# Token block with half-kept gated, shared and routed branches, then normalisation

A Trainium2 kernel in raw Bass, and a series of changes to it. Each change is traced through the code, then its result is given.

The kernel takes 2048 tokens in four blocks of 512, and each block walks `STEPS`, a list of matrix products cut into numbered weight granules. In the first block Scalar or GpSimd writes the high part of each raw granule and GpSimd subtracts to get the low part; the sync engine stores both in `split_w`, and later blocks reload them into the six-slot ring `w`. Tensor's `product` forms a partial product from three F32R matmuls into the PSUM banks. For the gated branch a 31-bit search finds one threshold per token: Vector counts two token tiles and Scalar two, under the semaphores `search` and `counted`, and `mask` then drops everything below it. Each engine walks the granules in its own queue, and semaphore counts supply the order between engines.

## The inputs

The reference program's inputs, by name, type and shape:

~~~text
L0_attn_x: float32 [4, 512, 1024]
L0_attn_w_gate: float32 [2752, 1024]
L0_attn_w_up: float32 [2752, 1024]
L0_attn_w_down: float32 [1024, 2752]
L0_ffn_gate_w: float32 [1024, 8]
L0_ffn_up_w: float32 [1024, 2048]
L0_ffn_down_w: float32 [2048, 1024]
L0_ffn_fc1_w: float32 [1024, 512]
L0_ffn_fc2_w: float32 [512, 1024]
L0_ffn_expert_w: float32 [512, 512]
L0_ffn_ln_gamma: float32 [1024]
L0_ffn_ln_beta: float32 [1024]
~~~

## The kernel

This version passes the check below. Parts that the changes do not touch are left out, as marked.

~~~python
from contextlib import ExitStack
import numpy as np
import concourse.bass as bass
from concourse import mybir
F32 = mybir.dt.float32
F32R = mybir.dt.float32r
I32 = mybir.dt.int32
U8 = mybir.dt.uint8
BF16 = mybir.dt.bfloat16
I16 = mybir.dt.int16
ALU = mybir.AluOpType
ACT = mybir.ActivationFunctionType
AX = mybir.AxisListType
P = 128
N = 512
TOKENS, HID = 2048, 1024
GATED, SHARED, LATENT, EXPERTS = 2752, 2048, 512, 8
KEPT = GATED - GATED // 2
EPS = 1e-5
TILES = N // P
BLOCKS = TOKENS // N
HK = HID // P
LK = LATENT // P
GK = -(-GATED // P)
LAST = GATED - (GK - 1) * P
PAD = P - LAST
assert PAD == LAST
GC = -(-GATED // N)
TAIL = GATED - (GC - 1) * N
SC = SHARED // N
RING = 6
RAW = 4
LAG = 4
BITS = 31
STEPS = [(("gate", c), HK) for c in range(GC)]
# ... lines 36 to 40 left out
GROUPS = [GC - 2, GC - 1, *range(GC - 2)]
CHUNKS = [c for g in GROUPS for c in range(4 * g, min(4 * g + 4, GK))]
START, END, SET = {}, {}, {}
# ... lines 44 to 47 left out
GRANULES = _m
ENDS = sorted(END.values())
INNER = GRANULES - len(STEPS)
TURN_AFTER = [5, 9, 13, 17]
AHEAD = 4
TURN_LEAD = 5
FILLED, USE = {}, {}
USES = [0] * 8
def _fill(key, bank):
    FILLED[key] = len(FILLED)
    USE[key] = (bank, USES[bank])
    USES[bank] += 1
# ... lines 60 to 75 left out
FILLS = len(FILLED)
FIRST = [("token", 0), ("token", 1), ("weights", 0), ("token", 2), ("token", 3), ("weights", 1)]
# ... lines 78 to 81 left out
FIRST_FILLS = _m
FIRST_USES = [2, 2, 2, 2, 2, 2, 2, 2]
def filled(b, key):
    left_out = 2 * TILES if b == BLOCKS - 1 and key[:2] == ("out", 1) else 0
    return FIRST_FILLS + b * FILLS + FILLED[key] + 1 - left_out
def emptied(b, key):
    bank, use = USE[key]
    return bank, 1 + FIRST_USES[bank] + b * USES[bank] + use + 1
def released(b, m):
    return b * INNER + sum(1 for x in range(m + 1) if x not in ENDS)
UP0, OUT0, OUT1 = START[("up", 0)], START[("out", 0)], START[("out", 1)]
HIGH_FROM = {"latent": 0, "hidden": LK, "turn": LK + SC * TILES, "token": LK + SC * TILES + GK}
HIGHS = LK + SC * TILES + GK + 2 * TILES
def highs(b, kind, n):
    return 2 * TILES + b * HIGHS + HIGH_FROM[kind] + n
READ_AT = {END[name] + LAG: name for name, _ in STEPS if name[0] in ("gate", "latent", "routed", "shared")}
READ_UP_AT = {END[("up", g)] + (2 if g == GROUPS[-1] else LAG): ("up", g) for g in range(GC - 1)}
NV = TILES // 2
NS = TILES - NV
VECTOR_TILES, SCALAR_TILES = range(NV), range(NV, TILES)
SEARCH_AT = {END[("gate", GC - 1)] + LAG + 1: 0}
while len(SEARCH_AT) < BITS:
    _last = max(SEARCH_AT)
    SEARCH_AT[_last + 3 + (len(SEARCH_AT) % 2 if len(SEARCH_AT) >= BITS // 2 else 0)] = len(SEARCH_AT)
SEARCH_FROM, SEARCH_END = min(SEARCH_AT), max(SEARCH_AT) + 3
MASK_AT = {max(SEARCH_END + 1 + i, END[("up", g)] + LAG + 1 if g < GC - 1 else 0): g
           for i, g in enumerate(GROUPS[:-1])}
MASK_AT[OUT0 + 3] = GROUPS[-1]
GATED_AT = {OUT0 - TURN_LEAD + c: c for c in range(GK)}
TURNED_AT = {OUT0 - TURN_LEAD + 3 + c: c for c in range(AHEAD)}
TURNED_AT.update({OUT0 + c: c for c in range(AHEAD, GK)})
assert len(GATED_AT) == GK and len(MASK_AT) == GC
READ_HIDDEN_AT = {END[("hidden", i)] + LAG: ("hidden", i) for i in range(SC)}
HIDDEN_AT = {END[("hidden", i)] + LAG + 1 + 2 * t: (i, t) for i in range(SC) for t in range(TILES)}
GPSIMD_HI = list(range(SEARCH_FROM, OUT0))
NORM_AT = [OUT0 + 6 + 3 * t for t in range(TILES)]
TOKENS_AT = [OUT0 + 20, OUT0 + 21, OUT1 + 10, OUT1 + 14]
RESIDUAL_LOAD = [UP0 + 2, UP0 + 3, NORM_AT[0] + 3, NORM_AT[1] + 3]
TOKENS_LOAD = [OUT0 + 14, OUT0 + 15, OUT1 + 7, OUT1 + 11]
def scalar_his(m):
    return sum(1 for x in range(m + 1) if x not in GPSIMD_HI)
def granule_read(eng, granule_used, bank_filled, b, m):
    if m in ENDS:
        name = next(s for s in END if END[s] == m)
        eng.wait_ge(bank_filled, filled(b, (*name, TILES - 1)))
    else:
        eng.wait_ge(granule_used, released(b, m))
def slot_loads(b, m):
    g = b * GRANULES + m
    return 16 * len(range(GRANULES + (g - GRANULES) % RING, g + 1, RING))
MAG_STEPS = (GC - 1) + 4
def searched(k):
    return 1 + k * (3 + NV)
SEARCHES = searched(BITS) + TILES + 4
def program(nc, x, w_gate, w_up, w_down, up_w, down_w, fc1_w, expert_w, fc2_w, gamma, beta, routed_w, y):
    ctx = ExitStack()
    with ctx:
        def sb(name, shape, dt):
            return ctx.enter_context(nc.sbuf_tensor(name, shape, dt))
        def over(name, shape, dt, offset):
            return nc.alloc_sbuf_tensor_at(name, shape, dt, offset=offset)
        def sem(name):
            return ctx.enter_context(nc.semaphore(name))
        split_w = nc.dram_tensor("split_w", (GRANULES, P, 2, N), F32, kind="Internal").ap()
        size = GK * TILES * P * 4
# ... lines 147 to 164 left out
        tok = [sb(f"tok{i}", [P, HK, N], F32R) for i in range(2)]
        raw = sb("raw", [P, RAW, N], F32)
        w = sb("w", [P, RING, 2, N], F32R)
        positive = sb("positive", [P, GK, TILES, P], U8)
        gamma_all = sb("gamma_all", [P, HID], F32)
        beta_all = sb("beta_all", [P, HID], F32)
        ident = sb("ident", [P, P], F32)
        junk_v = sb("junk_v", [P, GK, P], BF16)
        junk_s = sb("junk_s", [P, GK, P], U8)
        thr = sb("thr", [P, TILES], F32)
        cand = sb("cand", [P, TILES], F32)
        cnt = sb("cnt", [P, TILES], F32)
        step = sb("step", [P, TILES], F32)
        taken = sb("taken", [P, TILES], I32)
        extra = sb("extra", [P, TILES], F32)
        most = sb("most", [P, 32], F32)
        most_t = sb("most_t", [P, 32], F32)
        ties = sb("ties", [P, 1], I32)
        neg = sb("neg", [P, TILES], F32)
        top = sb("top", [P, TILES, 8], F32)
        route = sb("route", [P, TILES], F32)
        stats = sb("stats", [P, TILES, 2, 6], F32)
        mv = sb("mv", [P, TILES, 2], F32)
        var = sb("var", [P, TILES], F32)
        std = sb("std", [P, TILES], F32)
        rstd = sb("rstd", [P, TILES], F32)
        banks = [ctx.enter_context(nc.psum_tensor(f"bank{i}", [P, N], F32)) for i in range(8)]
# ... lines 192 to 244 left out
        def split_slot_free(eng, m):
            eng.wait_ge(raw_loaded[m % RAW], 16 * (m // RAW + 1))
            if m >= RING:
                granule_read(eng, granule_used, bank_filled, 0, m - RING)
                eng.wait_ge(split_stored[m % RING], 16 * (m // RING))
        def rows_of(t):
            return rows[:, t % 2, :]
        block = ctx.enter_context(nc.Block())
        @block.sync
        def _(sp):
            def load_raw(m):
                src, width = source(m)
                if m == START[("routed", 0)]:
                    sp.wait_ge(routed_stored, 32)
                sp.dma_start(raw[:, m % RAW, 0:width], src).then_inc(raw_loaded[m % RAW], 16)
            def store_split(m):
                width = source(m)[1]
                sp.dma_start(split_w[m, :, :, 0:width],
                             w[:, m % RING, :, 0:width].bitcast(F32)).then_inc(split_stored[m % RING], 16)
            def load_split(g):
                m, r = g % GRANULES, g % RING
                width = source(m)[1]
                sp.dma_start(w[:, r, :, 0:width].bitcast(F32), split_w[m, :, :, 0:width]).then_inc(split_loaded[r], 16)
            def load_rows(b, t):
                sp.dma_start(rows_of(t), x[(b * TILES + t) * P:(b * TILES + t + 1) * P, :])\
                  .then_inc(rows_loaded[t % 2], 16)
            def store(b, i, t):
                s = slice(i * N, (i + 1) * N)
                bank, value = emptied(b, ("out", i, t))
                sp.wait_ge(bank_emptied[bank], value)
                sp.dma_start(y[(b * TILES + t) * P:(b * TILES + t + 1) * P, s], acc[:, t, s]).then_inc(stored, 16)
            for t in range(2):
                load_rows(0, t)
            for k in range(LK):
                sp.dma_start(expert_raw[:, k, :], expert_w[k * P:(k + 1) * P, :]).then_inc(first_loaded[k], 16)
                sp.dma_start(fc2_raw[:, k, :], fc2_w[k * P:(k + 1) * P, :]).then_inc(first_loaded[k], 16)
            for t in range(2, TILES):
                sp.wait_ge(bank_filled, FIRST_AT[("token", t - 2)] + 2)
                load_rows(0, t)
            for m in range(RAW):
                load_raw(m)
            sp.dma_start(gamma_all[:, :], gamma.to_broadcast([P, HID])).then_inc(consts_loaded, 16)
            sp.dma_start(beta_all[:, :], beta.to_broadcast([P, HID])).then_inc(consts_loaded, 16)
            for h in range(2):
                s = slice(h * N, (h + 1) * N)
                for t in range(LK):
                    sp.wait_ge(bank_emptied[4 + t], 2 + h)
                sp.dma_start(routed_w[:, s].rearrange("(k p) n -> p k n", p=P), acc[:, :, s]).then_inc(routed_stored, 16)
            for b in range(BLOCKS):
                for m in range(GRANULES):
                    if b == 0:
                        sp.wait_ge(lo_ready, m + 1)
                        if m + RAW < GRANULES:
                            load_raw(m + RAW)
                        store_split(m)
                    if b * GRANULES + m + RING in range(GRANULES, BLOCKS * GRANULES):
                        granule_read(sp, granule_used, bank_filled, b, m)
                        if b == 0:
                            sp.wait_ge(split_stored[m % RING], 16 * (m // RING + 1))
                        load_split(b * GRANULES + m + RING)
                    for t in range(TILES):
                        if m == RESIDUAL_LOAD[t]:
                            if t < 2:
                                sp.wait_ge(bank_filled, filled(b, ("routed", 1, TILES - 1)))
                            else:
                                sp.wait_ge(apply_step, b * 4 * TILES + 4 * (t - 1))
                            load_rows(b, t)
                        if m == OUT1 + LAG + 2 + t:
                            store(b, 0, t)
                        if m == TOKENS_LOAD[t] and b + 1 < BLOCKS:
                            if t < 2:
                                sp.wait_ge(apply_step, b * 4 * TILES + 4 * (t + 3))
                            else:
                                sp.wait_ge(bank_filled, filled(b, ("token", t - 2, 1)))
                            load_rows(b + 1, t)
                for t in range(TILES):
                    store(b, 1, t)
            sp.wait_ge(stored, 16 * (2 * TILES * BLOCKS + 1))
        @block.gpsimd
        def _(pool):
            pool.memset(ident[:, :], 0.0).then_inc(ident_ready, 1)
            pool.wait_ge(ident_ready, 1)
            pool.affine_select(out=ident[:, :], in_=ident[:, :], compare_op=ALU.not_equal, fill=1.0,
                               base=0, pattern=[[-1, P]], channel_multiplier=1).then_inc(ident_ready, 1)
            for h in range(2):
                for k in range(LK):
                    if h == 0:
                        pool.wait_ge(first_hi, 2 * k + 1)
                        pool.tensor_tensor(expert[1][:, k, :], expert_raw[:, k, :], expert[0][:, k, :],
                                           ALU.subtract).then_inc(first_lo, 1)
                        pool.wait_ge(first_hi, 2 * k + 2)
                    s = slice(h * N, (h + 1) * N)
                    pool.tensor_tensor(fc2[1][:, k, s], fc2_raw[:, k, s], fc2[0][:, k, s],
                                       ALU.subtract).then_inc(first_lo, 1)
            for b in range(BLOCKS):
                for m in range(GRANULES):
                    width = source(m)[1]
                    r = m % RING
                    words, hi, lo = raw[:, m % RAW, 0:width], w[:, r, 0, 0:width], w[:, r, 1, 0:width]
                    if b == 0:
                        if m in GPSIMD_HI:
                            split_slot_free(pool, m)
                            pool.tensor_scalar(hi, words, 1.0, 1.0, ALU.mult, ALU.mult).then_inc(gpsimd_hi, 1)
                            pool.wait_ge(gpsimd_hi, GPSIMD_HI.index(m) + 1)
                        else:
                            pool.wait_ge(hi_ready, scalar_his(m))
                        pool.tensor_tensor(lo, words, hi, ALU.subtract).then_inc(lo_ready, 1)
                    if m in HIDDEN_AT:
                        i, t = HIDDEN_AT[m]
                        pool.wait_ge(operand_hi, highs(b, "hidden", i * TILES + t + 1))
                        n = i % 2 * TILES + t
                        pool.tensor_tensor(squares[:, n, :], squares[:, n, :], squares[:, n, :],
                                           ALU.mult).then_inc(squared, 1)
                    if m in GATED_AT:
                        c = CHUNKS[GATED_AT[m]]
                        pool.wait_ge(masked, (b * GC + GROUPS.index(c // 4) + 1) * TILES)
                        if c == GK - 1:
                            pool.tensor_tensor(prod[:, c, :, LAST:P], prod[:, c, :, 0:LAST], mag[:, c, :, 0:LAST],
                                               ALU.mult).then_inc(doubled, 1)
                            pool.wait_ge(doubled, b + 1)
                        units = slice(0, P if c < GK - 1 else LAST)
                        pool.tensor_tensor(prod[:, c, :, units], prod[:, c, :, units], mag[:, c, :, units],
                                           ALU.mult).then_inc(prod_ready, 1)
        @block.scalar
        def _(act):
            def split(m):
                width = source(m)[1]
                r = m % RING
                split_slot_free(act, m)
                act.activation(w[:, r, 0, 0:width], raw[:, m % RAW, 0:width], ACT.Copy).then_inc(hi_ready, 1)
            def standard(e, t):
                act.wait_ge(norm_step, 5 * e + 5)
                act.activation(std[:, t:t + 1], var[:, t:t + 1], ACT.Sqrt).then_inc(std_ready, 1)
            def count(b, k, n, t):
                act.wait_ge(search, b * SEARCHES + searched(k) + 1)
                if k or n:
                    act.wait_ge(counted, (b * BITS + k) * NS + n)
                act.activation(junk_s[:, :, :], mag[:, :, t, :], ACT.Sign, scale=-1.0,
                               bias=cand[:, t:t + 1], accum_out=cnt[:, t:t + 1]).then_inc(counted, 1)
            def turn_tokens(t, fills):
                for h in range(2):
                    act.wait_ge(bank_filled, fills[h])
                    half = HK // 2
                    act.activation(tok[0][:, h * half:(h + 1) * half, t * P:(t + 1) * P],
                                   banks[2 * (t % 2) + h][:, :].rearrange("p (k n) -> p k n", n=P),
                                   ACT.Copy).then_inc(operand_hi, 1)
            def read_step(b, name):
                kind, i = name
                if kind == "routed" and i == 0:
                    act.wait_ge(stored, 16 * (b * 2 * TILES + 1))
                    act.wait_ge(route_ready, (b + 1) * (TILES + 1))
                for t in range(TILES):
                    bank = USE[(*name, t)][0]
                    if kind == "gate":
                        act.wait_ge(bank_filled, filled(b, (*name, t)))
                        if i < GC - 1:
                            act.activation(mag[:, 4 * i:4 * i + 4, t, :],
                                           banks[bank][:, :].rearrange("p (k n) -> p k n", n=P),
                                           ACT.Silu).then_inc(bank_emptied[bank], 1)
                        else:
                            act.activation(mag[:, GK - 2, t, :], banks[bank][:, 0:P], ACT.Silu).then_inc(silu_done, 1)
                            act.activation(mag[:, GK - 1, t, 0:LAST], banks[bank][:, P:P + LAST],
                                           ACT.Silu).then_inc(silu_done, 1)
                    if kind == "latent":
                        act.wait_ge(bank_filled, filled(b, (*name, t)))
                        act.activation(latent[0][:, t, :], banks[bank][:, :], ACT.Copy).then_inc(operand_hi, 1)
                    if kind == "hidden":
                        act.wait_ge(bank_filled, filled(b, (*name, t)))
                        act.activation(squares[:, i % 2 * TILES + t, :], banks[bank][:, :],
                                       ACT.Relu).then_inc(bank_emptied[bank], 1)
                    if kind == "routed":
                        act.wait_ge(bank_filled, filled(b, (*name, t)))
                        act.activation(acc[:, t, i * N:(i + 1) * N], banks[bank][:, :], ACT.Copy,
                                       scale=route[:, t:t + 1]).then_inc(bank_emptied[bank], 1)
            def square_hidden(b, i, t):
                bank, value = emptied(b, ("hidden", i, t))
                n = i % 2 * TILES + t
                act.wait_ge(bank_emptied[bank], value)
                act.activation(hidden[0][:, n, :], squares[:, n, :], ACT.Square).then_inc(operand_hi, 1)
            act.sem_inc(stored, 16)
            def first_parts(k):
                act.wait_ge(first_loaded[k], 32)
                act.activation(expert[0][:, k, :], expert_raw[:, k, :], ACT.Copy).then_inc(first_hi, 1)
                act.activation(fc2[0][:, k, :], fc2_raw[:, k, :], ACT.Copy).then_inc(first_hi, 1)
            def first_tokens(t):
                turn_tokens(t, [FIRST_AT[("token", t)] + 1, FIRST_AT[("token", t)] + 2])
# ... lines 431 to 442 left out
            for b in range(BLOCKS):
                for m in range(GRANULES):
# ... lines 445 to 461 left out
                    if m in TURNED_AT:
                        i = TURNED_AT[m]
                        c, bank = CHUNKS[i], USE[("turn", 0, i)][0]
                        act.wait_ge(bank_filled, filled(b, ("turn", 0, i)))
                        act.activation(prod_t[0][:, c, :], banks[bank][:, :], ACT.Copy).then_inc(operand_hi, 1)
        @block.tensor
        def _(pe):
            def product(out, left, right, first, last):
                pe.matmul(out, left[0], right[0], start=first, stop=False)
                pe.matmul(out, left[0], right[1], start=False, stop=False)
                return pe.matmul(out, left[1], right[0], start=False, stop=last)
            def wait_bank(b, key):
                bank, value = emptied(b, key)
                pe.wait_ge(bank_emptied[bank], value - 1)
            def turn_token(t):
                for h in range(2):
                    for k in range(HK // 2):
                        last = pe.transpose(banks[2 * (t % 2) + h][:, k * P:(k + 1) * P],
                                            rows_of(t)[:, (h * HK // 2 + k) * P:(h * HK // 2 + k + 1) * P], ident[:, :])
                    last.then_inc(bank_filled, 1)
            def turn_product(b, i):
                c, bank = CHUNKS[i], USE[("turn", 0, i)][0]
                wait_bank(b, ("turn", 0, i))
                pe.wait_ge(prod_ready, b * GK + i + 1)
                for t in range(TILES):
                    last = pe.transpose(banks[bank][:, t * P:(t + 1) * P], prod[:, c, t, :], ident[:, :])
                last.then_inc(bank_filled, 1)
            def granule(b, name, k, count):
                kind, i = name
# ... lines 491 to 493 left out
                if b == 0:
                    pe.wait_ge(lo_ready, m + 1)
                else:
                    pe.wait_ge(split_loaded[r], slot_loads(b, m))
# ... lines 498 to 535 left out
            for kind, i in FIRST:
# ... lines 537 to 542 left out
                else:
                    for k in range(LK):
                        pe.wait_ge(first_lo, 2 * LK + k + 1 if i else 2 * k + 2)
                        for t in range(LK):
                            if k == 0 and i:
# ... lines 548 to 550 left out
                            if k == LK - 1:
                                last.then_inc(bank_filled, 1)
            for b in range(BLOCKS):
                for name, count in STEPS:
                    for k in range(count):
# ... lines 556 to 560 left out
                        if name == ("out", 1) and k in TURN_AFTER and b + 1 < BLOCKS:
                            t = TURN_AFTER.index(k)
                            pe.wait_ge(tokens_ready, TILES * (b + 1) + t + 1)
                            for h in range(2):
                                wait_bank(b, ("token", t, h))
                            turn_token(t)
        @block.vector
        def _(dve):
            def moments(e, t, src):
                dve.wait_ge(norm_step, 5 * e + 1)
                for h in range(2):
                    dve.bn_stats(stats[:, t, h, :], src[:, h * N:(h + 1) * N]).then_inc(norm_step, 1)
                dve.drain()
                dve.bn_aggr(mv[:, t, :], stats[:, t, :, :]).then_inc(norm_step, 1)
                dve.wait_ge(norm_step, 5 * e + 4)
                dve.tensor_scalar(var[:, t:t + 1], mv[:, t, 1:2], EPS, None, ALU.add).then_inc(norm_step, 1)
            def inverse(e, t):
                dve.wait_ge(std_ready, e + 1)
                dve.reciprocal(rstd[:, t:t + 1], std[:, t:t + 1]).then_inc(norm_step, 1)
                dve.wait_ge(norm_step, 5 * e + 6)
            def normalise(e, t, loads):
                dve.wait_ge(rows_loaded[t % 2], 16 * loads)
                moments(e, t, rows_of(t))
                inverse(e, t)
                dve.tensor_scalar(rows_of(t), rows_of(t), mv[:, t, 0:1], rstd[:, t:t + 1], ALU.subtract,
                                  ALU.mult).then_inc(tokens_ready, 1)
            def turn_tokens(t, highs):
                for h in range(2):
                    half = HK // 2
                    bank = 2 * (t % 2) + h
                    s = slice(t * P, (t + 1) * P)
                    dve.wait_ge(operand_hi, highs + h + 1)
                    dve.tensor_tensor(tok[1][:, h * half:(h + 1) * half, s],
                                      banks[bank][:, :].rearrange("p (k n) -> p k n", n=P),
                                      tok[0][:, h * half:(h + 1) * half, s], ALU.subtract).then_inc(bank_emptied[bank], 1)
            def read_gate(b, c):
# ... lines 597 to 604 left out
                for i, (ks, ns) in enumerate(parts):
                    dve.tensor_scalar(positive[:, ks, :, ns], mag[:, ks, :, ns], 0.0, 2.0, ALU.is_ge,
                                      ALU.mult).then_inc(signs_done, 1)
                    dve.wait_ge(signs_done, b * (GC + 1) + c + i + 1)
                    bits = mag[:, ks, :, ns].bitcast(I32)
                    dve.tensor_scalar(bits, bits, 0x7FFFFFFF, None, ALU.bitwise_and).then_inc(mag_ready, 1)
            def read_logits(b):
                for t in range(TILES):
                    bank = USE[("gate", GC - 1, t)][0]
                    dve.max(top[:, t, :], banks[bank][:, TAIL:TAIL + EXPERTS]).then_inc(route_ready, 1)
                dve.wait_ge(route_ready, b * (TILES + 1) + TILES)
                dve.tensor_tensor(route[:, :], top[:, :, 0], top[:, :, 1], ALU.add).then_inc(route_ready, 1)
            def read_step(b, name):
                kind, i = name
                if kind == "gate":
                    read_gate(b, i)
                    if i == GC - 1:
                        read_logits(b)
                        dve.memset(mag[:, GK - 1, :, LAST:P], -1.0).then_inc(mag_ready, 1)
                        dve.memset(prod[:, GK - 1, :, LAST:P], 0.0).then_inc(mag_ready, 1)
                        for t in range(TILES):
                            bank = USE[("gate", GC - 1, t)][0]
                            for ks, ns, first in ((GK - 2, slice(0, P), TAIL + EXPERTS),
                                                  (GK - 1, slice(0, LAST), TAIL + EXPERTS + P)):
                                ins = dve.scalar_tensor_tensor(
                                    out=prod[:, ks, t, ns], in0=positive[:, ks, t, ns], scalar=-1.0,
                                    in1=banks[bank][:, first:first + ns.stop], op0=ALU.add, op1=ALU.mult)
                                ins.then_inc(bank_emptied[bank] if ks == GK - 1 else kept, 1)
                for t in range(TILES):
                    key = (*name, t)
                    bank, value = USE[key][0], emptied(b, key)[1]
                    cols = slice(i % 2 * N, (i % 2 + 1) * N)
                    if kind == "latent":
                        dve.wait_ge(operand_hi, highs(b, kind, t + 1))
                        dve.tensor_tensor(latent[1][:, t, :], banks[bank][:, :], latent[0][:, t, :],
                                          ALU.subtract).then_inc(bank_emptied[bank], 1)
                    if kind == "shared":
                        dve.wait_ge(bank_filled, filled(b, key))
                        over_bank, over_value = emptied(b, ("routed" if i < 2 else "shared", i % 2, t))
                        dve.wait_ge(bank_emptied[over_bank], over_value)
                        dve.tensor_tensor(acc[:, t, cols], banks[bank][:, :], acc[:, t, cols],
                                          ALU.add).then_inc(bank_emptied[bank], 1)
                    if kind == "up":
                        dve.wait_ge(bank_filled, filled(b, key))
                        dve.scalar_tensor_tensor(out=prod[:, 4 * i:4 * i + 4, t, :],
                                                 in0=positive[:, 4 * i:4 * i + 4, t, :], scalar=-1.0,
                                                 in1=banks[bank][:, :].rearrange("p (k n) -> p k n", n=P),
                                                 op0=ALU.add, op1=ALU.mult).then_inc(bank_emptied[bank], 1)
            def settle(b, k):
                at = b * SEARCHES + searched(k) + 1 + NV
                dve.wait_ge(counted, (b * BITS + k + 1) * NS)
                dve.wait_ge(search, at)
                dve.scalar_tensor_tensor(out=step[:, :], in0=cnt[:, :], scalar=float(PAD + 1), in1=cand[:, :],
                                         op0=ALU.is_le, op1=ALU.mult).then_inc(search, 1)
                dve.wait_ge(search, at + 1)
                dve.tensor_tensor(thr[:, :], thr[:, :], step[:, :], ALU.max).then_inc(search, 1)
                dve.wait_ge(search, at + 2)
            def search_bit(b, k):
                at = b * SEARCHES + searched(k)
                dve.wait_ge(search, at)
                dve.tensor_scalar(cand[:, :].bitcast(I32), thr[:, :].bitcast(I32), 1 << (BITS - 1 - k), None,
                                  ALU.bitwise_or).then_inc(search, 1)
                for i, t in enumerate(VECTOR_TILES):
                    dve.wait_ge(search, at + 1 + i)
                    dve.tensor_scalar(junk_v[:, :, :], mag[:, :, t, :], cand[:, t:t + 1], float(1 - (GATED - KEPT)),
                                      ALU.is_lt, ALU.add, accum_out=cnt[:, t:t + 1]).then_inc(search, 1)
            def drop_ties(b):
                at = b * SEARCHES + searched(BITS)
                for t in range(TILES):
                    dve.wait_ge(search, at + t)
                    dve.tensor_scalar(junk_v[:, :, :], mag[:, :, t, :], thr[:, t:t + 1], None, ALU.is_ge, ALU.add,
                                      accum_out=cnt[:, t:t + 1]).then_inc(search, 1)
                dve.wait_ge(search, at + TILES)
                dve.tensor_scalar(extra[:, :], cnt[:, :], -float(KEPT), None, ALU.add).then_inc(search, 1)
                dve.wait_ge(search, at + TILES + 1)
                dve.tensor_reduce(most[:, 0:1], extra[:, :], AX.X, ALU.max).then_inc(search, 1)
                dve.wait_ge(search, at + TILES + 2)
                dve.transpose(most_t[:, :], most[:, :]).then_inc(search, 1)
                dve.wait_ge(search, at + TILES + 3)
                dve.tensor_reduce(ties[:, :], most_t[:, :], AX.X, ALU.max).then_inc(search, 1)
                dve.drain()
                excess = sum(dve.value_load(ties[q:q + 1, 0:1], min_val=0, max_val=GATED) for q in range(0, P, 32))
                with dve.If(excess > 0):
                    dve.scalar_tensor_tensor(out=cand[:, :], in0=thr[:, :], scalar=0.7 * 2.0 ** -23, in1=thr[:, :],
                                             op0=ALU.mult, op1=ALU.add)
                    for t in range(TILES):
                        dve.drain()
                        dve.tensor_scalar(junk_v[:, :, :], mag[:, :, t, :], cand[:, t:t + 1], None, ALU.is_ge,
                                          ALU.add, accum_out=cnt[:, t:t + 1])
                    dve.drain()
                    dve.tensor_scalar(taken[:, :], cnt[:, :], float(KEPT), None, ALU.is_ge)
                    dve.tensor_scalar(neg[:, :], cnt[:, :], -float(KEPT), None, ALU.add)
                    dve.drain()
                    dve.copy_predicated(thr[:, :], taken[:, :], cand[:, :])
                    dve.copy_predicated(extra[:, :], taken[:, :], neg[:, :])
                    dve.drain()
                    dve.tensor_scalar(neg[:, :], thr[:, :], -1.0, None, ALU.mult)
                    equal = junk_s[:, :, :].rearrange("p k n -> p (k n)")
                    rank = junk_v[:, :, :].bitcast(I16).rearrange("p k n -> p (k n)")
                    for t in range(TILES):
                        dve.drain()
                        dve.tensor_scalar(junk_s[:, :, :], mag[:, :, t, :], thr[:, t:t + 1], None, ALU.is_equal)
                        dve.drain()
                        dve.tensor_tensor_scan(rank, equal, equal, 0.0, ALU.add, ALU.max)
                        dve.drain()
                        dve.scalar_tensor_tensor(out=equal, in0=rank, scalar=extra[:, t:t + 1], in1=equal,
                                                 op0=ALU.is_le, op1=ALU.mult)
                        dve.drain()
                        dve.scalar_tensor_tensor(out=mag[:, :, t, :], in0=junk_s[:, :, :], scalar=neg[:, t:t + 1],
                                                 in1=mag[:, :, t, :], op0=ALU.mult, op1=ALU.add)
                    dve.drain()
            def mask(b, g):
                ks = slice(4 * g, min(4 * g + 4, GK))
                for t in range(TILES):
                    bank, value = emptied(b, ("up", g, t) if g < GC - 1 else ("gate", g, t))
                    dve.wait_ge(bank_emptied[bank], value)
                    if g == GC - 1:
                        dve.wait_ge(kept, (b + 1) * TILES)
                    dve.scalar_tensor_tensor(out=prod[:, ks, t, :], in0=mag[:, ks, t, :], scalar=thr[:, t:t + 1],
                                             in1=prod[:, ks, t, :], op0=ALU.is_ge, op1=ALU.mult)\
                       .then_inc(masked, 1)
            def add_out(b, i):
                for t in range(TILES):
                    bank = USE[("out", i, t)][0]
                    dve.wait_ge(bank_filled, filled(b, ("out", i, t)))
                    dve.wait_ge(apply_step, (b * TILES + t + 1) * 4)
                    dve.tensor_tensor(acc[:, t, i * N:(i + 1) * N], banks[bank][:, :], acc[:, t, i * N:(i + 1) * N],
                                      ALU.add).then_inc(bank_emptied[bank], 1)
            def apply_norm(b, t):
                at = (b * TILES + t) * 4
                dve.tensor_scalar(acc[:, t, :], acc[:, t, :], mv[:, t, 0:1], rstd[:, t:t + 1], ALU.subtract,
                                  ALU.mult).then_inc(apply_step, 1)
                dve.wait_ge(apply_step, at + 1)
                dve.tensor_tensor(acc[:, t, :], acc[:, t, :], gamma_all[:, :], ALU.mult).then_inc(apply_step, 1)
            def apply_rest(b, t):
                at = (b * TILES + t) * 4
                dve.wait_ge(apply_step, at + 2)
                dve.tensor_tensor(acc[:, t, :], acc[:, t, :], beta_all[:, :], ALU.add).then_inc(apply_step, 1)
                dve.wait_ge(apply_step, at + 3)
                dve.wait_ge(rows_loaded[t % 2], 16 * (2 + 4 * b + t // 2 + 1))
                dve.tensor_tensor(acc[:, t, :], acc[:, t, :], rows_of(t), ALU.add).then_inc(apply_step, 1)
            def first_copy(h):
                for t in range(LK):
                    dve.wait_ge(bank_filled, FIRST_AT[("weights", h)] + t + 1)
                    dve.tensor_copy(acc[:, t, h * N:(h + 1) * N], banks[4 + t][:, :]).then_inc(bank_emptied[4 + t], 1)
            dve.sem_inc(norm_step, 1)
# ... lines 751 to 756 left out
            turn_tokens(1, 2)
            normalise(2, 2, 2)
            normalise(3, 3, 2)
            first_copy(0)
            turn_tokens(2, 4)
            turn_tokens(3, 6)
            first_copy(1)
            dve.wait_ge(consts_loaded, 32)
            for b in range(BLOCKS):
                for m in range(GRANULES):
                    if m in READ_AT:
                        read_step(b, READ_AT[m])
                    if m - 1 in HIDDEN_AT:
                        i, t = HIDDEN_AT[m - 1]
                        n = i % 2 * TILES + t
                        dve.wait_ge(squared, b * SC * TILES + i * TILES + t + 1)
                        dve.tensor_tensor(hidden[1][:, n, :], squares[:, n, :], hidden[0][:, n, :],
                                          ALU.subtract).then_inc(hidden_lo, 1)
                    if m in READ_UP_AT:
                        read_step(b, READ_UP_AT[m])
                    if m == SEARCH_FROM:
                        dve.wait_ge(mag_ready, (b + 1) * MAG_STEPS)
                        dve.memset(thr[:, :], 0.0).then_inc(search, 1)
                    if m in SEARCH_AT:
                        if SEARCH_AT[m]:
                            settle(b, SEARCH_AT[m] - 1)
                        search_bit(b, SEARCH_AT[m])
                    if m == SEARCH_END:
                        settle(b, BITS - 1)
                        drop_ties(b)
                    if m in MASK_AT:
                        mask(b, MASK_AT[m])
                    for t in range(TILES):
                        if m == NORM_AT[t]:
                            for i in (2, 3):
# ... lines 792 to 813 left out
def kernel(**inputs):
# ... lines 815 to 828 left out
    args = [nc.dram_tensor(f"{k}_dram", v.shape, F32, kind="ExternalInput").ap() for k, v in arrays.items()]
    y = nc.dram_tensor("y_dram", (TOKENS, HID), F32, kind="ExternalOutput").ap()
    routed_w = nc.dram_tensor("routed_w", (LATENT, HID), F32, kind="Internal").ap()
# ... lines 832 to 835 left out
~~~

## The check

Each version is built for the chip and then run in the instruction-level simulator with its race detector on. The run must end, and the outputs must be finite and agree with the reference within bounds. A version can fail by a data race (a PSUM bank conflict among them), a semaphore race, a deadlock, NaN or inf, wrong values, a read of memory that it has not written, or a refusal by the build. The simulator fills memory that was never written with NaN and refuses most reads of bytes that still belong to an earlier tile.

## Change 1, to the kernel above

~~~diff
--- before.py
+++ after.py
@@ -113,6 +113,8 @@
 assert len(GATED_AT) == GK and len(MASK_AT) == GC
 READ_HIDDEN_AT = {END[("hidden", i)] + LAG: ("hidden", i) for i in range(SC)}
 HIDDEN_AT = {END[("hidden", i)] + LAG + 1 + 2 * t: (i, t) for i in range(SC) for t in range(TILES)}
+SQUARE_LAG = 2
+BEHIND = RING - 1
 GPSIMD_HI = list(range(SEARCH_FROM, OUT0))
 NORM_AT = [OUT0 + 6 + 3 * t for t in range(TILES)]
 TOKENS_AT = [OUT0 + 20, OUT0 + 21, OUT1 + 10, OUT1 + 14]
@@ -290,35 +292,38 @@
                 for t in range(LK):
                     sp.wait_ge(bank_emptied[4 + t], 2 + h)
                 sp.dma_start(routed_w[:, s].rearrange("(k p) n -> p k n", p=P), acc[:, :, s]).then_inc(routed_stored, 16)
-            for b in range(BLOCKS):
-                for m in range(GRANULES):
+            for g in range(BLOCKS * GRANULES + BEHIND):
+                if g < GRANULES:
+                    sp.wait_ge(lo_ready, g + 1)
+                    if g + RAW < GRANULES:
+                        load_raw(g + RAW)
+                    store_split(g)
+                if g < BEHIND:
+                    continue
+                b, m = divmod(g - BEHIND, GRANULES)
+                if g - BEHIND + RING in range(GRANULES, BLOCKS * GRANULES):
+                    granule_read(sp, granule_used, bank_filled, b, m)
                     if b == 0:
-                        sp.wait_ge(lo_ready, m + 1)
-                        if m + RAW < GRANULES:
-                            load_raw(m + RAW)
-                        store_split(m)
-                    if b * GRANULES + m + RING in range(GRANULES, BLOCKS * GRANULES):
-                        granule_read(sp, granule_used, bank_filled, b, m)
-                        if b == 0:
-                            sp.wait_ge(split_stored[m % RING], 16 * (m // RING + 1))
-                        load_split(b * GRANULES + m + RING)
+                        sp.wait_ge(split_stored[m % RING], 16 * (m // RING + 1))
+                    load_split(g - BEHIND + RING)
+                for t in range(TILES):
+                    if m == RESIDUAL_LOAD[t]:
+                        if t < 2:
+                            sp.wait_ge(bank_filled, filled(b, ("routed", 1, TILES - 1)))
+                        else:
+                            sp.wait_ge(apply_step, b * 4 * TILES + 4 * (t - 1))
+                        load_rows(b, t)
+                    if m == OUT1 + LAG + 2 + t:
+                        store(b, 0, t)
+                    if m == TOKENS_LOAD[t] and b + 1 < BLOCKS:
+                        if t < 2:
+                            sp.wait_ge(apply_step, b * 4 * TILES + 4 * (t + 3))
+                        else:
+                            sp.wait_ge(bank_filled, filled(b, ("token", t - 2, 1)))
+                        load_rows(b + 1, t)
+                if m == GRANULES - 1:
                     for t in range(TILES):
-                        if m == RESIDUAL_LOAD[t]:
-                            if t < 2:
-                                sp.wait_ge(bank_filled, filled(b, ("routed", 1, TILES - 1)))
-                            else:
-                                sp.wait_ge(apply_step, b * 4 * TILES + 4 * (t - 1))
-                            load_rows(b, t)
-                        if m == OUT1 + LAG + 2 + t:
-                            store(b, 0, t)
-                        if m == TOKENS_LOAD[t] and b + 1 < BLOCKS:
-                            if t < 2:
-                                sp.wait_ge(apply_step, b * 4 * TILES + 4 * (t + 3))
-                            else:
-                                sp.wait_ge(bank_filled, filled(b, ("token", t - 2, 1)))
-                            load_rows(b + 1, t)
-                for t in range(TILES):
-                    store(b, 1, t)
+                        store(b, 1, t)
             sp.wait_ge(stored, 16 * (2 * TILES * BLOCKS + 1))
         @block.gpsimd
         def _(pool):
@@ -349,8 +354,8 @@
                         else:
                             pool.wait_ge(hi_ready, scalar_his(m))
                         pool.tensor_tensor(lo, words, hi, ALU.subtract).then_inc(lo_ready, 1)
-                    if m in HIDDEN_AT:
-                        i, t = HIDDEN_AT[m]
+                    if m - SQUARE_LAG in HIDDEN_AT:
+                        i, t = HIDDEN_AT[m - SQUARE_LAG]
                         pool.wait_ge(operand_hi, highs(b, "hidden", i * TILES + t + 1))
                         n = i % 2 * TILES + t
                         pool.tensor_tensor(squares[:, n, :], squares[:, n, :], squares[:, n, :],
@@ -766,8 +771,8 @@
                 for m in range(GRANULES):
                     if m in READ_AT:
                         read_step(b, READ_AT[m])
-                    if m - 1 in HIDDEN_AT:
-                        i, t = HIDDEN_AT[m - 1]
+                    if m - SQUARE_LAG - 1 in HIDDEN_AT:
+                        i, t = HIDDEN_AT[m - SQUARE_LAG - 1]
                         n = i % 2 * TILES + t
                         dve.wait_ge(squared, b * SC * TILES + i * TILES + t + 1)
                         dve.tensor_tensor(hidden[1][:, n, :], squares[:, n, :], hidden[0][:, n, :],
~~~

The sync engine's main loop now runs split stores ahead of ring reloads, row loads and output stores, which trail by `BEHIND` granules, and the `squares` work on GpSimd and Vector moves `SQUARE_LAG` granules later. Two things are to be checked: whether every `rows_loaded` wait can be met without a `lo_ready` that depends on it, and whether `squares` stays unoverwritten until its delayed readers finish.

`rows_loaded[0]` rises by 16 per load of an even row tile. Up to the next block's token tile 2 there are six: two in the prologue, two from `RESIDUAL_LOAD`, then `TOKENS_LOAD[0]` and `TOKENS_LOAD[2]`, so that tile needs 96. The sync loop meets m == OUT1 + 7 for the sixth load only at g = OUT1 + 12, behind `sp.wait_ge(lo_ready, g + 1)`. `TOKENS_LOAD` leads `TOKENS_AT` by 6, 6, 3 and 3 granules; the trail is 5.

At granule OUT1 + 10 Vector therefore waits for 96 in `normalise`. `moments` has not begun, so Scalar waits on `norm_step` in `standard`. Granules from OUT0 on are outside `GPSIMD_HI`, so their high parts come from `split` on that same FIFO queue, and the one for OUT1 + 11 stands behind. GpSimd waits on `hi_ready`, `lo_ready` stays at OUT1 + 11, and sync at g = OUT1 + 11 wants OUT1 + 12, one iteration short of the load. The circle is closed.

In `squares` the multiply still waits for `operand_hi` and the subtraction for `squared`; neither takes part.

Verdict: it deadlocks.

Result: the version deadlocked.

~~~text
DeadlockException: Deadlock detected!
simulate(): machine quiescent with 53 timeline(s) still parked — deadlock:
  core 0 I-18777: parked on SemWait { wait: SyncWait { sync_type: semaphore, id: 116, ant_name: Some("rows_loaded0"), wait_mode: sem_ge_imm, wait_value: Some(96), wait_reg: None }, receive_overhead_ns: 11 }
  core 0 I-3103: parked on SemWait { wait: SyncWait { sync_type: semaphore, id: 120, ant_name: Some("hi_ready"), wait_mode: sem_ge_imm, wait_value: Some(86), wait_reg: None }, receive_overhead_ns: 35 }
  core 0 I-3105: parked on DeviceAcquire { device: Engine { engine: Pool, component: WAIT_STAGE }, role: OTHER, parts: DeviceParts { mask: 65535, mode: 0 } }
  core 0 I-3107: parked on DeviceAcquire { device: Engine { engine: Pool, component: WAIT_STAGE }, role: OTHER, parts: DeviceParts { mask: 65535, mode: 0 } }
[cut]
~~~

## Change 2, to the kernel above

This one passes the check and is taken as given; some later changes start from it.

~~~diff
--- before.py
+++ after.py
@@ -113,6 +113,8 @@
 assert len(GATED_AT) == GK and len(MASK_AT) == GC
 READ_HIDDEN_AT = {END[("hidden", i)] + LAG: ("hidden", i) for i in range(SC)}
 HIDDEN_AT = {END[("hidden", i)] + LAG + 1 + 2 * t: (i, t) for i in range(SC) for t in range(TILES)}
+SQUARE_LAG = 2
+BEHIND = RING - 1
 GPSIMD_HI = list(range(SEARCH_FROM, OUT0))
 NORM_AT = [OUT0 + 6 + 3 * t for t in range(TILES)]
 TOKENS_AT = [OUT0 + 20, OUT0 + 21, OUT1 + 10, OUT1 + 14]
@@ -290,18 +292,23 @@
                 for t in range(LK):
                     sp.wait_ge(bank_emptied[4 + t], 2 + h)
                 sp.dma_start(routed_w[:, s].rearrange("(k p) n -> p k n", p=P), acc[:, :, s]).then_inc(routed_stored, 16)
-            for b in range(BLOCKS):
-                for m in range(GRANULES):
+            for g in range(BLOCKS * GRANULES + BEHIND):
+                if g < GRANULES:
+                    sp.wait_ge(lo_ready, g + 1)
+                    if g + RAW < GRANULES:
+                        load_raw(g + RAW)
+                    store_split(g)
+                if g >= BEHIND and g - BEHIND + RING in range(GRANULES, BLOCKS * GRANULES):
+                    b, m = divmod(g - BEHIND, GRANULES)
+                    granule_read(sp, granule_used, bank_filled, b, m)
                     if b == 0:
-                        sp.wait_ge(lo_ready, m + 1)
-                        if m + RAW < GRANULES:
-                            load_raw(m + RAW)
-                        store_split(m)
-                    if b * GRANULES + m + RING in range(GRANULES, BLOCKS * GRANULES):
-                        granule_read(sp, granule_used, bank_filled, b, m)
-                        if b == 0:
-                            sp.wait_ge(split_stored[m % RING], 16 * (m // RING + 1))
-                        load_split(b * GRANULES + m + RING)
+                        sp.wait_ge(split_stored[m % RING], 16 * (m // RING + 1))
+                    load_split(g - BEHIND + RING)
+                if g - BEHIND in range(GRANULES - 1, BLOCKS * GRANULES, GRANULES):
+                    for t in range(TILES):
+                        store((g - BEHIND) // GRANULES, 1, t)
+                if g not in range(GRANULES, GRANULES + BEHIND):
+                    b, m = divmod(g if g < GRANULES else g - BEHIND, GRANULES)
                     for t in range(TILES):
                         if m == RESIDUAL_LOAD[t]:
                             if t < 2:
@@ -317,8 +324,6 @@
                             else:
                                 sp.wait_ge(bank_filled, filled(b, ("token", t - 2, 1)))
                             load_rows(b + 1, t)
-                for t in range(TILES):
-                    store(b, 1, t)
             sp.wait_ge(stored, 16 * (2 * TILES * BLOCKS + 1))
         @block.gpsimd
         def _(pool):
@@ -766,8 +771,8 @@
                 for m in range(GRANULES):
                     if m in READ_AT:
                         read_step(b, READ_AT[m])
-                    if m - 1 in HIDDEN_AT:
-                        i, t = HIDDEN_AT[m - 1]
+                    if m - SQUARE_LAG - 1 in HIDDEN_AT:
+                        i, t = HIDDEN_AT[m - SQUARE_LAG - 1]
                         n = i % 2 * TILES + t
                         dve.wait_ge(squared, b * SC * TILES + i * TILES + t + 1)
                         dve.tensor_tensor(hidden[1][:, n, :], squares[:, n, :], hidden[0][:, n, :],
~~~

## Change 3, on top of change 2

~~~diff
--- before.py
+++ after.py
@@ -324,6 +324,8 @@
                             else:
                                 sp.wait_ge(bank_filled, filled(b, ("token", t - 2, 1)))
                             load_rows(b + 1, t)
+                for t in range(TILES):
+                    store(b, 1, t)
             sp.wait_ge(stored, 16 * (2 * TILES * BLOCKS + 1))
         @block.gpsimd
         def _(pool):
@@ -354,8 +356,8 @@
                         else:
                             pool.wait_ge(hi_ready, scalar_his(m))
                         pool.tensor_tensor(lo, words, hi, ALU.subtract).then_inc(lo_ready, 1)
-                    if m in HIDDEN_AT:
-                        i, t = HIDDEN_AT[m]
+                    if m - SQUARE_LAG in HIDDEN_AT:
+                        i, t = HIDDEN_AT[m - SQUARE_LAG]
                         pool.wait_ge(operand_hi, highs(b, "hidden", i * TILES + t + 1))
                         n = i % 2 * TILES + t
                         pool.tensor_tensor(squares[:, n, :], squares[:, n, :], squares[:, n, :],
~~~

The sync loop gains four `store(b, 1, t)` calls at the end of every `g` iteration, and GpSimd's in-place multiply of `squares` moves `SQUARE_LAG` granules later. Two things are to be checked: whether GpSimd's multiply still falls between the `operand_hi` it awaits and Vector's read of `squares`, and whether each `bank_emptied` wait in `store` can be met at the iteration that issues it.

GpSimd's multiply for (i, t) waits for `operand_hi` at `highs(b, "hidden", i * TILES + t + 1)`, which counts the Square of that tile, and Vector waits for `squared` at b * 16 + 4i + t + 1. GpSimd now runs it two granules past the `HIDDEN_AT` key and Vector three, so the multiply still falls between Square and subtraction.

The new loop stands inside `for g`. At g = 0 sync waits for `lo_ready` 1, issues `load_raw(4)` and `store_split(0)`, sets b, m = 0, 0, and meets `store(0, 1, 0)`, which waits for the bank of ("out", 1, 0) to be emptied. Raw granules 0 to 4 have been loaded. Granule 5 needs `raw_loaded[1]` at 32, and `load_raw(5)` belongs to g = 1, behind that wait. Scalar stops in `split_slot_free`, `lo_ready` stays at 5, and Tensor's `pe.wait_ge(lo_ready, m + 1)` wants 6. `STEPS` opens with 48 gate granules, so Tensor never fills the out banks, `add_out` never empties them, and sync never moves.

The stores also repeat on every iteration and would overrun `stored`, but g = 0 is never left.

Verdict: it deadlocks.

Result: the version deadlocked.

~~~text
DeadlockException: Deadlock detected!
simulate(): machine quiescent with 53 timeline(s) still parked — deadlock:
  core 0 I-10232: parked on SemWait { wait: SyncWait { sync_type: semaphore, id: 101, ant_name: Some("raw_loaded1"), wait_mode: sem_ge_imm, wait_value: Some(32), wait_reg: None }, receive_overhead_ns: 8 }
  core 0 I-10235: parked on DeviceAcquire { device: Engine { engine: Activation, component: WAIT_STAGE }, role: OTHER, parts: DeviceParts { mask: 65535, mode: 0 } }
  core 0 I-103: parked on SemWait { wait: SyncWait { sync_type: semaphore, id: 128, ant_name: Some("bank_emptied4"), wait_mode: sem_ge_imm, wait_value: Some(20), wait_reg: None }, receive_overhead_ns: 0 }
  core 0 I-12414: parked on DeviceAcquire { device: Engine { engine: PE, component: WAIT_STAGE }, role: OTHER, parts: DeviceParts { mask: 65535, mode: 0 } }
[cut]
~~~

## Change 4, on top of change 2

~~~diff
--- before.py
+++ after.py
@@ -133,7 +133,7 @@
     return 16 * len(range(GRANULES + (g - GRANULES) % RING, g + 1, RING))
 MAG_STEPS = (GC - 1) + 4
 def searched(k):
-    return 1 + k * (3 + NV)
+    return 1 + k * (2 + NV)
 SEARCHES = searched(BITS) + TILES + 4
 def program(nc, x, w_gate, w_up, w_down, up_w, down_w, fc1_w, expert_w, fc2_w, gamma, beta, routed_w, y):
     ctx = ExitStack()
@@ -176,7 +176,7 @@
         thr = sb("thr", [P, TILES], F32)
         cand = sb("cand", [P, TILES], F32)
         cnt = sb("cnt", [P, TILES], F32)
-        step = sb("step", [P, TILES], F32)
+        refused = sb("refused", [P, TILES], I32)
         taken = sb("taken", [P, TILES], I32)
         extra = sb("extra", [P, TILES], F32)
         most = sb("most", [P, 32], F32)
@@ -354,8 +354,8 @@
                         else:
                             pool.wait_ge(hi_ready, scalar_his(m))
                         pool.tensor_tensor(lo, words, hi, ALU.subtract).then_inc(lo_ready, 1)
-                    if m in HIDDEN_AT:
-                        i, t = HIDDEN_AT[m]
+                    if m - SQUARE_LAG in HIDDEN_AT:
+                        i, t = HIDDEN_AT[m - SQUARE_LAG]
                         pool.wait_ge(operand_hi, highs(b, "hidden", i * TILES + t + 1))
                         n = i % 2 * TILES + t
                         pool.tensor_tensor(squares[:, n, :], squares[:, n, :], squares[:, n, :],
@@ -381,7 +381,7 @@
                 act.wait_ge(norm_step, 5 * e + 5)
                 act.activation(std[:, t:t + 1], var[:, t:t + 1], ACT.Sqrt).then_inc(std_ready, 1)
             def count(b, k, n, t):
-                act.wait_ge(search, b * SEARCHES + searched(k) + 1)
+                act.wait_ge(search, b * SEARCHES + searched(k))
                 if k or n:
                     act.wait_ge(counted, (b * BITS + k) * NS + n)
                 act.activation(junk_s[:, :, :], mag[:, :, t, :], ACT.Sign, scale=-1.0,
@@ -656,21 +656,20 @@
                                                  in1=banks[bank][:, :].rearrange("p (k n) -> p k n", n=P),
                                                  op0=ALU.add, op1=ALU.mult).then_inc(bank_emptied[bank], 1)
             def settle(b, k):
-                at = b * SEARCHES + searched(k) + 1 + NV
+                at = b * SEARCHES + searched(k) + NV
+                bit = 1 << (BITS - 1 - k)
+                after = cand if k + 1 < BITS else thr
                 dve.wait_ge(counted, (b * BITS + k + 1) * NS)
                 dve.wait_ge(search, at)
-                dve.scalar_tensor_tensor(out=step[:, :], in0=cnt[:, :], scalar=float(PAD + 1), in1=cand[:, :],
-                                         op0=ALU.is_le, op1=ALU.mult).then_inc(search, 1)
+                dve.tensor_scalar(refused[:, :], cnt[:, :], float(PAD + 1), float(bit), ALU.is_gt,
+                                  ALU.mult).then_inc(search, 1)
                 dve.wait_ge(search, at + 1)
-                dve.tensor_tensor(thr[:, :], thr[:, :], step[:, :], ALU.max).then_inc(search, 1)
-                dve.wait_ge(search, at + 2)
+                dve.scalar_tensor_tensor(out=after[:, :].bitcast(I32), in0=cand[:, :].bitcast(I32), scalar=bit >> 1,
+                                         in1=refused[:, :], op0=ALU.bitwise_or, op1=ALU.bitwise_xor).then_inc(search, 1)
             def search_bit(b, k):
                 at = b * SEARCHES + searched(k)
-                dve.wait_ge(search, at)
-                dve.tensor_scalar(cand[:, :].bitcast(I32), thr[:, :].bitcast(I32), 1 << (BITS - 1 - k), None,
-                                  ALU.bitwise_or).then_inc(search, 1)
                 for i, t in enumerate(VECTOR_TILES):
-                    dve.wait_ge(search, at + 1 + i)
+                    dve.wait_ge(search, at + i)
                     dve.tensor_scalar(junk_v[:, :, :], mag[:, :, t, :], cand[:, t:t + 1], float(1 - (GATED - KEPT)),
                                       ALU.is_lt, ALU.add, accum_out=cnt[:, t:t + 1]).then_inc(search, 1)
             def drop_ties(b):
@@ -781,7 +780,7 @@
                         read_step(b, READ_UP_AT[m])
                     if m == SEARCH_FROM:
                         dve.wait_ge(mag_ready, (b + 1) * MAG_STEPS)
-                        dve.memset(thr[:, :], 0.0).then_inc(search, 1)
+                        dve.memset(cand[:, :].bitcast(I32), 1 << (BITS - 1)).then_inc(search, 1)
                     if m in SEARCH_AT:
                         if SEARCH_AT[m]:
                             settle(b, SEARCH_AT[m] - 1)
~~~

The threshold search now updates `cand` directly through an integer `refused` mask, using one `search` increment fewer per bit, and GpSimd's `squares` multiply moves `SQUARE_LAG` granules later. Two things are to be checked: whether every `search` wait, including that in `count`, follows the write of the `cand` it needs, and whether `settle` produces the right integer bits in `cand` and finally in `thr`.

In block 0 the memset of `cand` makes `search` 1, bit 0's two Vector counts make 2 and 3, and `settle` makes 4 and 5, the last with the write of bit 1's `cand`. `searched(1)` is 1 + (2 + 2) = 5, and every later bit adds four again. `count` waits for `searched(k)`, hence for the write of its own `cand`; Vector's counts wait for that value and one more. `settle` asks for `searched(k) + 2` and for `counted` at (b * 31 + k + 1) * 2, so the four columns of `cnt` are ready and both engines have finished reading `cand` before it is rewritten. `drop_ties` adds 8 to 125, the 133 of `SEARCHES`.

The first candidate is bit 30 alone. Where `cnt` is above 65, `refused` is `float(bit)`, a power of two that int32 holds exactly; elsewhere it is 0. Both tensors of the second instruction are int32: the OR raises the next bit, and the XOR takes the refused one away. For k = 30 the next bit is 1 >> 1 = 0 and the target is `thr`, whose write gives the 125 that `drop_ties` waits for. GpSimd's `squares` multiply, now two granules past its `HIDDEN_AT` key, still waits for `operand_hi`, and Vector's subtraction, three past it, for `squared`.

Verdict: it passes the check.

Result: the version passed the check.

## Change 5, on top of change 4

~~~diff
--- before.py
+++ after.py
@@ -102,7 +102,7 @@
 SEARCH_AT = {END[("gate", GC - 1)] + LAG + 1: 0}
 while len(SEARCH_AT) < BITS:
     _last = max(SEARCH_AT)
-    SEARCH_AT[_last + 3 + (len(SEARCH_AT) % 2 if len(SEARCH_AT) >= BITS // 2 else 0)] = len(SEARCH_AT)
+    SEARCH_AT[_last + 3] = len(SEARCH_AT)
 SEARCH_FROM, SEARCH_END = min(SEARCH_AT), max(SEARCH_AT) + 3
 MASK_AT = {max(SEARCH_END + 1 + i, END[("up", g)] + LAG + 1 if g < GC - 1 else 0): g
            for i, g in enumerate(GROUPS[:-1])}
@@ -381,7 +381,7 @@
                 act.wait_ge(norm_step, 5 * e + 5)
                 act.activation(std[:, t:t + 1], var[:, t:t + 1], ACT.Sqrt).then_inc(std_ready, 1)
             def count(b, k, n, t):
-                act.wait_ge(search, b * SEARCHES + searched(k))
+                act.wait_ge(search, b * SEARCHES + searched(k) + 1)
                 if k or n:
                     act.wait_ge(counted, (b * BITS + k) * NS + n)
                 act.activation(junk_s[:, :, :], mag[:, :, t, :], ACT.Sign, scale=-1.0,
~~~

Search steps in `SEARCH_AT` are now three granules apart throughout, and `count` on Scalar waits for a `search` value one higher. Two things are to be checked: whether Vector can raise `search` to `searched(k) + 1` without first needing that bit's `counted`, and whether the shifted `MASK_AT` keeps `GC` distinct entries, each after `drop_ties` and its group's read.

In the version it starts from, bit k's `cand` is complete when `search` stands at 1 + 4k within its block. `search_bit` then waits for 1 + 4k and 2 + 4k, and its two counts raise `search` to 2 + 4k and 3 + 4k. Neither of these waits names `counted`, which stands in `settle` for the same bit, queued behind both counts. `count` now asks for 2 + 4k, the first Vector count, so that value comes without Scalar's counts of bit k. Scalar's two counts then raise `counted` and release `settle`, which rewrites `cand` for the next bit. No circle arises.

All thirty gaps in `SEARCH_AT` are now 3, so `SEARCH_END` is `SEARCH_FROM` + 93; eight gaps of 4 made it 101. The first five mask keys are at least `SEARCH_END + 1 + i`, past `drop_ties` at `SEARCH_END`. For an up group they are also at least one past its `READ_UP_AT` key, and group 5 is read at `SEARCH_FROM` - 1. The key `OUT0 + 3` does not move. `assert len(GATED_AT) == GK and len(MASK_AT) == GC` holds the keys to six distinct ones before anything is built.

Verdict: it passes the check.

Result: the version passed the check.
